# A change to a kernel

A Trainium2 kernel in Tile for eight cores. Each change is traced through the code before it is run; then its result is given, and at the end why.

## The reference

~~~python
import numpy as np
import jax
import jax.numpy as jnp
def _softmax(x, axis=-1):
    return jax.nn.softmax(x, axis=axis)
def _gelu(x):
    return jax.nn.gelu(x, approximate=True)
def _silu(x):
    return jax.nn.silu(x)
def _sigmoid(x):
    return jax.nn.sigmoid(x)
def _layernorm(x, axis=-1, eps=1e-05):
    m = jnp.mean(x, axis=axis, keepdims=True)
    v = jnp.var(x, axis=axis, keepdims=True)
    return (x - m) / jnp.sqrt(v + eps)
def _scatter_add(tgt, idx, src, axis=0):
    return tgt.at[idx].add(src)
def _segment_sum(src, seg, n):
    return jax.ops.segment_sum(src, seg, n)
kernel_name = 'mk_adj_resnorm_d2_adj_r2_051084'
def setup_float32(seed: int=0):
    np.random.seed(seed)
    _w = jnp.asarray
    def _rec_inputs():
        import jax
        import jax.numpy as jnp
        _gk = jax.random.key(0)
        x = 7.22e-05 + 1 * jax.random.normal(jax.random.fold_in(_gk, 1), (128, 128, 512), jnp.float32)
        _w = (1.0 + jnp.arange(128, dtype=jnp.float32)) ** (-0.5)
        _w = _w / _w.mean()
        _pij = jnp.clip(0.125 * _w[:, None] * _w[None, :], 0.0, 1.0)
        _a = jax.random.uniform(jax.random.fold_in(_gk, 2), (128, 128, 128)) < _pij
        _a = jnp.logical_or(_a, jnp.swapaxes(_a, -1, -2))
        _a = jnp.logical_or(_a, jnp.eye(128, dtype=bool))
        _af = _a.astype(jnp.float32)
        _af = _af * jax.random.uniform(jax.random.fold_in(_gk, 3), (128, 128, 128), jnp.float32, 0.05, 4.42607)
        adj = _af
        return (x, adj)
    x, adj = _rec_inputs()
    def _L0_gnn_setup():
        import jax, jax.numpy as jnp
        import numpy as np
        NUM_HEADS = 16
        key = jax.random.key(0)
        ks = jax.random.split(key, 7)
        B, N, D = (16, 256, 512)
        return {'x': jax.random.normal(ks[0], (B, N, D), dtype=jnp.float32), 'spatial_encoding': jax.random.normal(ks[1], (B, N, N), dtype=jnp.float32), 'edge_encoding': jax.random.normal(ks[2], (B, N, N), dtype=jnp.float32), 'Wq': jax.random.normal(ks[3], (D, D), dtype=jnp.float32) * D ** (-0.5), 'Wk': jax.random.normal(ks[4], (D, D), dtype=jnp.float32) * D ** (-0.5), 'Wv': jax.random.normal(ks[5], (D, D), dtype=jnp.float32) * D ** (-0.5), 'Wo': jax.random.normal(ks[6], (D, D), dtype=jnp.float32) * D ** (-0.5)}
    _L0_gnn_all = _L0_gnn_setup()
    _L0_gnn_in = {k: v for k, v in _L0_gnn_all.items() if k in ('Wq', 'Wk', 'Wv', 'Wo')}
    del _L0_gnn_all
    def _L1_gnn_setup():
        import jax, jax.numpy as jnp
        import numpy as np
        B, N, H, E = (64, 256, 512, 4)
        BN_EPS = 1e-05
        key = jax.random.key(0)
        ks = jax.random.split(key, 6)
        x = jax.random.normal(ks[0], (B, N, H), dtype=jnp.float32)
        adj = jax.random.uniform(ks[1], (B, N, N), dtype=jnp.float32)
        stdv = 1.0 / np.sqrt(H)
        expert_w = jax.random.uniform(ks[2], (E, H, H), minval=-stdv, maxval=stdv, dtype=jnp.float32)
        r_std = 1.0 / np.sqrt(H)
        router_w = jax.random.uniform(ks[3], (H, E), minval=-r_std, maxval=r_std, dtype=jnp.float32)
        router_b = jax.random.uniform(ks[4], (E,), minval=-r_std, maxval=r_std, dtype=jnp.float32)
        bn_gamma = jnp.ones((E, H), dtype=jnp.float32)
        bn_beta = jnp.zeros((E, H), dtype=jnp.float32)
        return {'x': x, 'adj': adj, 'router_w': router_w, 'router_b': router_b, 'expert_w': expert_w, 'bn_gamma': bn_gamma, 'bn_beta': bn_beta}
    _L1_gnn_all = _L1_gnn_setup()
    _L1_gnn_in = {k: v for k, v in _L1_gnn_all.items() if k in ('router_w', 'router_b', 'expert_w', 'bn_gamma', 'bn_beta')}
    del _L1_gnn_all
    return {'x': x, 'adj': adj, 'L0_gnn_Wq': _L0_gnn_in['Wq'], 'L0_gnn_Wk': _L0_gnn_in['Wk'], 'L0_gnn_Wv': _L0_gnn_in['Wv'], 'L0_gnn_Wo': _L0_gnn_in['Wo'], 'L1_gnn_router_w': _L1_gnn_in['router_w'], 'L1_gnn_router_b': _L1_gnn_in['router_b'], 'L1_gnn_expert_w': _L1_gnn_in['expert_w'], 'L1_gnn_bn_gamma': _L1_gnn_in['bn_gamma'], 'L1_gnn_bn_beta': _L1_gnn_in['bn_beta']}
def reference_float32(x, adj, L0_gnn_Wq, L0_gnn_Wk, L0_gnn_Wv, L0_gnn_Wo, L1_gnn_router_w, L1_gnn_router_b, L1_gnn_expert_w, L1_gnn_bn_gamma, L1_gnn_bn_beta):
    import jax
    import jax.numpy as jnp
    def _L0_gnn_ref(x, spatial_encoding, edge_encoding, Wq, Wk, Wv, Wo):
        import jax, jax.numpy as jnp
        import numpy as np
        NUM_HEADS = 16
        B, N, D = x.shape
        H = NUM_HEADS
        hd = D // H
        scale = D ** (-0.5)
        def split_heads(t):
            return t.reshape(B, N, H, hd).transpose(0, 2, 1, 3)
        q = split_heads(x @ Wq.T)
        k = split_heads(x @ Wk.T)
        v = split_heads(x @ Wv.T)
        bias = (spatial_encoding + edge_encoding)[:, None]
        a = jnp.einsum('bhnd,bhmd->bhnm', q, k) * scale + bias
        row_nonzero = jnp.any(a != 0, axis=-1, keepdims=True)
        a = jnp.where(row_nonzero, a, -jnp.inf)
        p = jax.nn.softmax(a, axis=-1)
        p = jnp.where(jnp.isnan(p), 0.0, p)
        o = jnp.einsum('bhnm,bhmd->bhnd', p, v)
        o = o.transpose(0, 2, 1, 3).reshape(B, N, D)
        return o @ Wo.T
    def _L1_gnn_ref(x, adj, router_w, router_b, expert_w, bn_gamma, bn_beta):
        import jax, jax.numpy as jnp
        import numpy as np
        B, N, H, E = (64, 256, 512, 4)
        BN_EPS = 1e-05
        scores = x.mean(axis=1) @ router_w + router_b
        top1 = jnp.argmax(scores, axis=-1)
        n_exp = expert_w.shape[0]
        W = expert_w[top1]
        support = jnp.einsum('bnh,bhk->bnk', x, W)
        out = jnp.einsum('bnm,bmk->bnk', adj, support)
        s = jax.ops.segment_sum(out.sum(axis=1), top1, num_segments=n_exp)
        ss = jax.ops.segment_sum((out * out).sum(axis=1), top1, num_segments=n_exp)
        cnt = jax.ops.segment_sum(jnp.ones_like(top1, dtype=out.dtype), top1, num_segments=n_exp) * out.shape[1]
        cnt = jnp.maximum(cnt, 1.0)[:, None]
        mean = s / cnt
        var = ss / cnt - mean * mean
        m = mean[top1][:, None, :]
        inv = jax.lax.rsqrt(var[top1][:, None, :] + BN_EPS)
        y = (out - m) * inv * bn_gamma[top1][:, None, :] + bn_beta[top1][:, None, :]
        return jax.nn.relu(y)
    x = _layernorm(x + _L0_gnn_ref(x, adj, adj, L0_gnn_Wq, L0_gnn_Wk, L0_gnn_Wv, L0_gnn_Wo), axis=-1)
    x = _layernorm(x + _L1_gnn_ref(x, adj, L1_gnn_router_w, L1_gnn_router_b, L1_gnn_expert_w, L1_gnn_bn_gamma, L1_gnn_bn_beta), axis=-1)
    return x
_drawn_inputs = setup_float32
def setup_float32(seed=0):
    import zlib
    import numpy as np
    out = dict(_drawn_inputs(seed))
    spreads = {'L1_gnn_bn_gamma': (1.0, 0.2), 'L1_gnn_bn_beta': (0.0, 0.1)}
    factors = {}
    for name, (base, spread) in spreads.items():
        noise = np.random.default_rng([zlib.crc32(name.encode()), seed]).standard_normal(out[name].shape)
        drawn = base * np.exp(spread * noise) if base else spread * noise
        out[name] = jnp.asarray(drawn.astype(out[name].dtype))
    for name, factor in factors.items():
        out[name] = (out[name] * factor).astype(out[name].dtype)
    return out
def setup_inputs():
    return {k: jnp.asarray(v).astype(jnp.bfloat16) for k, v in setup_float32(0).items()}
def reference(**inputs):
    out = reference_float32(**{k: v.astype(jnp.float32) for k, v in inputs.items()})
    return jax.tree.map(lambda v: v.astype(jnp.bfloat16), out)
~~~

## The kernel

This version passes the check below. Lines that stand in the diff are not repeated here, as marked.

~~~python
from contextlib import nullcontext
from concourse import mybir
import concourse.bass as bass
from concourse.masks import make_identity
from concourse.libnrt import PhysicalAddress, logical_to_physical_core_id
from concourse.replica_groups import get_dma_mask_from_physical
F32 = mybir.dt.float32
BF = mybir.dt.bfloat16
I32 = mybir.dt.int32
ACT = mybir.ActivationFunctionType
OP = mybir.AluOpType
AX = mybir.AxisListType
NB = 16
G = 4
NH = 16
HD = 32
D = 512
N = 128
PIECES = (1,) * 16
SCALE = D ** -0.5
GROUPS = [list(range(8))]
def input_shard_spec():
    c = ("core_a", "core_b", "hbm")
    return {"x": (c, None, None), "adj": (c, None, None)}
def kernel(tc, ins, outs):
    nc = tc.nc
    x_d, adj_d, out_d = ins["x"], ins["adj"], outs[0]
    with tc.sbuf_pool(name="per", bufs=1) as per:
        x1 = [per.tile([128, D], BF, name=f"x1_{b}") for b in range(NB)]
        ob = [per.tile([128, D], BF, name=f"ob_{b}") for b in range(NB)]
# ... lines 31 to 60 stand in the diff
        tc.sbuf_pool(name="wk", bufs=2) as wk,
        tc.sbuf_pool(name="sm", bufs=4) as sm,
        tc.psum_pool(name="pw", bufs=7) as pw,
        tc.psum_pool(name="pst", bufs=1) as pst,
    ):
        xs = []
        adj = []
        wn = {}
        wT = {}
        for nm in ("Wq", "Wk", "Wv", "Wo"):
            wn[nm] = c1.tile([128, 4, D], BF, name=f"n{nm}")
            wT[nm] = c1.tile([128, 4, D], BF, name=f"t{nm}")
        ew = c1.tile([128, 4 * 4 * D], BF, name="ew")
        rw = c1.tile([128, 4, 4], BF, name="rw")
        rb = c1.tile([128, 4], BF, name="rb")
# ... lines 76 to 82 stand in the diff
        adj_all = c1.tile([128, NB, N], BF, name="adj_all")
        def load_x(g):
            t = c1.tile([128, G, D], BF, name=f"x_{g}")
            sl = slice(g * G, g * G + G)
            if g == 0:
                for i in range(G):
                    nc.sync.dma_start(out=t[:, i, :], in_=x_d[i])
            else:
                nc.sync.dma_start(out=t[:], in_=x_d[sl].rearrange("b n d -> n b d"))
            nc.sync.dma_start(out=adj_all[:, sl, :], in_=adj_d[sl].rearrange("b n m -> n b m"))
            for i in range(G):
                xs.append(t[:, i, :])
                adj.append(adj_all[:, g * G + i, :])
        def load_w(nm, eng):
            eng.dma_start(out=wn[nm][:], in_=ins["L0_gnn_" + nm].rearrange("(c p) i -> p c i", p=128))
        load_w("Wq", nc.scalar)
        load_x(0)
        load_w("Wk", nc.scalar)
        load_w("Wv", nc.scalar)
        load_w("Wo", nc.scalar)
        load_x(1)
        with nc.allow_non_contiguous_dma("small parameter loads"):
            nc.sync.dma_start(out=rw[:], in_=ins["L1_gnn_router_w"].rearrange("(c p) e -> p c e", p=128))
            nc.sync.dma_start(out=rb[:], in_=ins["L1_gnn_router_b"][:].partition_broadcast(128))
        load_x(2)
        load_x(3)
        for e in range(4):
            nc.sync.dma_start(out=ew[:, e * 2048:(e + 1) * 2048].rearrange("p (c k) -> p c k", c=4),
                              in_=ins["L1_gnn_expert_w"][e].rearrange("(c p) k -> p c k", p=128))
        with nc.allow_non_contiguous_dma("small parameter loads"):
            for e in range(4):
                nc.sync.dma_start(out=gam[:, e, :], in_=ins["L1_gnn_bn_gamma"][e].rearrange("(c p) -> p c", p=128))
# ... lines 115 to 121 stand in the diff
            for e in range(4):
                nc.gpsimd.memset(io4[:, g, e:e + 1], float(e - 4))
        nc.gpsimd.memset(o1[:], 1.0)
        nc.gpsimd.tensor_scalar(out=rbm[:], in0=rb[:], scalar1=1.0 / 128, scalar2=None, op0=OP.mult)
        def transpose_w(nm):
            for ic in range(4):
                pt = pw.tile([128, D], BF, name="pt", tag="w")
# ... lines 129 to 135 stand in the diff
        xaT, qT, kT, pt_, ot_, zT_ = {}, {}, {}, {}, {}, {}
        def xT(b):
            g, i = divmod(b, G)
            if i == 0:
                xaT[g] = wk.tile([128, 4, G * N], BF, name="xaT", bufs=3)
            pt = pw.tile([128, 5, N], BF, name="pt", tag="w")
            for c in range(4):
                nc.tensor.transpose(pt[:, c, :], xs[b][:, c * 128:(c + 1) * 128], ident[:])
            nc.tensor.transpose(pt[:, 4, :], adj[b], ident[:])
            nc.vector.tensor_copy(xaT[g][:, :, i * N:(i + 1) * N], pt[:, 0:4, :])
            nc.vector.tensor_copy(aT[:, b, :], pt[:, 4, :])
            nc.scalar.activation(E[:, b, :], aT[:, b, :], ACT.Exp, scale=2.0)
        def qk(g, c, which):
            dst, nm = ((qT, "Wq"), (kT, "Wk"))[which]
            if c == 0:
                dst[g] = wk.tile([128, 4, G * N], BF, name="qT" if which == 0 else "kT")
            pp = pw.tile([128, D], F32, name="pp", tag="w")
            for k in range(4):
                nc.tensor.matmul(pp[:], wT[nm][:, k, c * 128:(c + 1) * 128], xaT[g][:, k, :], start=(k == 0), stop=(k == 3))
            nc.scalar.copy(dst[g][:, c, :], pp[:])
        def vproj(b):
            g, i = divmod(b, G)
            v = vt[b % 4]
            pv = pw.tile([128, D], F32, name="pv", tag="w")
            for k in range(4):
                nc.tensor.matmul(pv[:], xaT[g][:, k, i * N:(i + 1) * N], wT["Wv"][:, k, :], start=(k == 0), stop=(k == 3))
            nc.scalar.copy(v[:, :, 0:HD], pv[:].rearrange("p (h d) -> p h d", h=NH))
        def scores(b):
            g, i = divmod(b, G)
            sl = slice(i * N, (i + 1) * N)
            s4 = [pw.tile([128, 4, N], F32, name=f"s{j}", tag="w") for j in range(4)]
            for c in range(4):
                for j in range(4):
                    pr = slice(32 * j, 32 * j + 32)
                    nc.tensor.matmul(s4[j][:, c, :], kT[g][pr, c, sl], qT[g][pr, c, sl], start=True, stop=True, skip_group_check=True)
            p = pt_[b] = wk.tile([128, NH, N], BF, name="p", bufs=3)
            for j in range(4):
                nc.scalar.activation(p[:, j * 4:j * 4 + 4, :], s4[j][:], ACT.Exp, scale=SCALE)
            for half in range(2):
                hs = slice(half * 8, half * 8 + 8)
                nc.vector.tensor_tensor(out=p[:, hs, :], in0=p[:, hs, :], in1=E[:, b, :].unsqueeze(1).to_broadcast([128, 8, N]), op=OP.mult)
        def pv(b):
            p, v = pt_[b], vt[b % 4]
            ot = ot_[b] = wk.tile([128, NH, HD], BF, name="ot")
            for hf in range(2):
                o = pw.tile([128, 8, HD + 1], F32, name="o", tag="w")
                for q in range(8):
                    h = hf * 8 + q
                    nc.tensor.matmul(o[:, q, :], p[:, (h % 4) * 4 + h // 4, :], v[:, h, :], start=True, stop=True, skip_group_check=True)
                rs = rsall[:, b, hf * 8:hf * 8 + 8].unsqueeze(2)
                nc.vector.reciprocal(rs, o[:, :, HD:HD + 1])
                nc.vector.tensor_tensor(out=ot[:, hf * 8:hf * 8 + 8, :], in0=o[:, :, 0:HD], in1=rs.to_broadcast([128, 8, HD]), op=OP.mult)
        def oTr(b):
            otf = ot_[b][:].rearrange("p h d -> p (h d)")
            po = pw.tile([128, 4, N], BF, name="po", tag="w")
            for c in range(4):
                nc.tensor.transpose(po[:, c, :], otf[:, c * 128:(c + 1) * 128], ident[:])
            oT = ot_[b] = wk.tile([128, 4, N], BF, name="oT")
            nc.vector.tensor_copy(oT[:], po[:])
        def wo_ln(b, pe_res=False):
            oT = ot_[b]
            pa = pw.tile([128, D], F32, name="pa", tag="w")
            if pe_res:
                nc.tensor.matmul(pa[:], ident[:], xs[b], start=True, stop=False)
            for c in range(4):
                nc.tensor.matmul(pa[:], oT[:, c, :], wT["Wo"][:, c, :], start=(c == 0 and not pe_res), stop=(c == 3))
            if pe_res:
                h_ = pa
            else:
                h_ = wk.tile([128, D], F32, name="h_")
                nc.vector.tensor_tensor(out=h_[:], in0=pa[:], in1=xs[b], op=OP.add)
            bs = sm.tile([128, 6], F32, name="bs")
            nc.vector.bn_stats(bs[:], h_[:])
            mv = sm.tile([128, 2], F32, name="mv")
            nc.vector.bn_aggr(mv[:], bs[:])
            ve = sm.tile([128, 1], F32, name="ve")
            nc.gpsimd.tensor_scalar(out=ve[:], in0=mv[:, 1:2], scalar1=1e-5, scalar2=None, op0=OP.add)
            rstd = sm.tile([128, 1], F32, name="rstd")
            nc.gpsimd.tensor_tensor(out=rstd[:], in0=ve[:], in1=mhalf[:], op=OP.pow)
            nc.vector.tensor_scalar(out=x1[b][:], in0=h_[:], scalar1=mv[:, 0:1], scalar2=rstd[:], op0=OP.subtract, op1=OP.mult)
        def attn_safe(b):
            g, i = divmod(b, G)
            sl = slice(i * N, (i + 1) * N)
            v = vt[b % 4]
            ot = ot_[b] = wk.tile([128, NH, HD], BF, name="ot")
            a2 = wk.tile([128, N], F32, name="a2", bufs=1)
            nc.vector.tensor_scalar(out=a2[:], in0=adj[b], scalar1=2.0, scalar2=None, op0=OP.mult)
            for j in range(4):
                s4 = pw.tile([128, 4, N], F32, name="s4", tag="w")
                pr = slice(32 * j, 32 * j + 32)
                for c in range(4):
                    nc.tensor.matmul(s4[:, c, :], qT[g][pr, c, sl], kT[g][pr, c, sl], start=True, stop=True, skip_group_check=True)
                lg = wk.tile([128, 4, N], F32, name="lg", bufs=1)
                nc.vector.scalar_tensor_tensor(out=lg[:], in0=s4[:], scalar=SCALE, in1=a2[:].unsqueeze(1).to_broadcast([128, 4, N]),
                                               op0=OP.mult, op1=OP.add)
                mx = sm.tile([128, 4, 1], F32, name="mx_s")
                mn = sm.tile([128, 4, 1], F32, name="mn_s")
                nc.vector.tensor_reduce(out=mx[:], in_=lg[:], axis=AX.X, op=OP.max)
                nc.vector.tensor_reduce(out=mn[:], in_=lg[:], axis=AX.X, op=OP.min)
                nc.vector.tensor_tensor(out=lg[:], in0=lg[:], in1=mx[:].to_broadcast([128, 4, N]), op=OP.subtract)
                nc.vector.tensor_tensor(out=mx[:], in0=mx[:], in1=mn[:], op=OP.subtract)
                nz = sm.tile([128, 4, 1], F32, name="nz_s")
                nc.vector.tensor_scalar(out=nz[:], in0=mn[:], scalar1=0.0, scalar2=None, op0=OP.not_equal)
                nc.vector.tensor_scalar(out=mx[:], in0=mx[:], scalar1=0.0, scalar2=None, op0=OP.not_equal)
                nc.vector.tensor_tensor(out=nz[:], in0=nz[:], in1=mx[:], op=OP.max)
                pe_ = wk.tile([128, 4, N], BF, name="pe_", bufs=1)
                nc.scalar.activation(pe_[:], lg[:], ACT.Exp)
                sr = sm.tile([128, 4, 1], F32, name="sr_s")
                nc.vector.tensor_reduce(out=sr[:], in_=pe_[:], axis=AX.X, op=OP.add)
                nc.vector.reciprocal(sr[:], sr[:])
                nc.vector.tensor_tensor(out=sr[:], in0=sr[:], in1=nz[:], op=OP.mult)
                pT = pw.tile([128, 4, N], BF, name="pT", tag="w")
                for c in range(4):
                    nc.tensor.transpose(pT[:, c, :], pe_[:, c, :], ident[:])
                ps = wk.tile([128, 4, N], BF, name="ps", bufs=1)
                nc.vector.tensor_copy(ps[:], pT[:])
                o = pw.tile([128, 4, HD + 1], F32, name="o_s", tag="w")
                for c in range(4):
                    nc.tensor.matmul(o[:, c, :], ps[:, c, :], v[:, c * 4 + j, :], start=True, stop=True, skip_group_check=True)
                nc.vector.tensor_tensor(out=ot[:].rearrange("p (c j) d -> p j c d", j=4)[:, j], in0=o[:, :, 0:HD], in1=sr[:].to_broadcast([128, 4, HD]), op=OP.mult)
        def guard():
            bad = c1.tile([128, 2, NB * NH], F32, name="bad")
            rf = rsall[:].rearrange("p b h -> p (b h)")
            lo, hi = (1 - 1e-5) / 128, (1 + 1e-5) / 128
            nc.gpsimd.tensor_scalar(out=bad[:, 0, :], in0=rf, scalar1=2.0 ** -100, scalar2=2.0 ** 30, op0=OP.max, op1=OP.min)
            nc.gpsimd.tensor_scalar(out=bad[:, 1, :], in0=rf, scalar1=lo, scalar2=hi, op0=OP.max, op1=OP.min)
            nc.vector.tensor_tensor(out=bad[:, 0, :], in0=bad[:, 0, :], in1=rf, op=OP.not_equal)
            nc.vector.tensor_tensor(out=bad[:, 1, :], in0=bad[:, 1, :], in1=rf, op=OP.is_equal)
            b2 = sm.tile([128, 2], F32, name="b2")
            nc.vector.tensor_reduce(out=b2[:, 0:1], in_=bad[:], axis=AX.XY, op=OP.add)
            nc.vector.tensor_reduce(out=b2[:, 1:2], in_=amx[:], axis=AX.X, op=OP.max)
            nc.vector.tensor_scalar(out=b2[:, 1:2], in0=b2[:, 1:2], scalar1=13.5, scalar2=None, op0=OP.is_gt)
# ... lines 268 to 274 stand in the diff
        def guard_E(g):
            nc.vector.tensor_reduce(out=amx[:, g:g + 1], in_=aT[:, g * G:g * G + G, :].rearrange("p b n -> p (b n)"),
                                    axis=AX.X, op=OP.max, apply_absolute_value=True)
        R = 2
        pr_, xh_ = {}, {}
        def rA(b0):
            pr = pr_[b0] = pw.tile([128, R, 8], F32, name="pr", tag="w")
            for i in range(R):
                for c in range(4):
                    nc.tensor.matmul(pr[:, i, c:c + 1], x1[b0 + i][:, c * 128:(c + 1) * 128], o128[:], start=True, stop=True, skip_group_check=True)
            xh = sm.tile([128, R, 4], BF, name="xh")
            nc.vector.tensor_copy(xh[:], pr[:, :, 0:4])
            xl = sm.tile([128, R, 4], BF, name="xl")
            nc.vector.tensor_tensor(out=xl[:], in0=pr[:, :, 0:4], in1=xh[:], op=OP.subtract)
            xh_[b0] = xh, xl
        def rB(b0):
            pr = pr_[b0]
            for i in range(R):
                nc.tensor.matmul(pr[:, i, 4:8], o1[:], rbm[:], start=True, stop=False, skip_group_check=True)
                for q, src in enumerate(xh_[b0]):
                    for c in range(4):
                        nc.tensor.matmul(pr[:, i, 4:8], src[:, i, c:c + 1].to_broadcast([128, 128]), rw[:, c, :],
                                         start=False, stop=(q == 1 and c == 3), skip_group_check=True)
            sl = slice(b0, b0 + R)
            mx = sm.tile([128, R, 1], F32, name="mx")
            nc.vector.tensor_reduce(out=mx[:], in_=pr[:, :, 4:8], axis=AX.X, op=OP.max)
            eq = sm.tile([128, R, 4], F32, name="eq")
            nc.vector.tensor_tensor(out=eq[:], in0=pr[:, :, 4:8], in1=mx[:].to_broadcast([128, R, 4]), op=OP.is_ge)
            nc.vector.tensor_tensor(out=eq[:], in0=eq[:], in1=io4[:, 0:R, :], op=OP.mult)
# ... lines 304 to 310 stand in the diff
        def zt(b):
            pz = pw.tile([128, 4, N], F32, name="pz", tag="w")
            for c in range(4):
                nc.tensor.matmul(pz[:, c, :], x1[b][:, c * 128:(c + 1) * 128], aT[:, b, :], start=True, stop=True, skip_group_check=True)
            zT_[b] = wk.tile([128, 4, N], BF, name="zT", bufs=9)
            nc.scalar.copy(zT_[b][:], pz[:])
        def moe(b):
            ev = nc.tensor.value_load(idx_i[0:1, b:b + 1], min_val=0, max_val=3)
            pu = pw.tile([128, D], F32, name="pu", tag="w")
            for c in range(4):
                nc.tensor.matmul(pu[:], zT_[b][:, c, :], ew[:, bass.ds(ev * 2048 + c * 512, 512)], start=(c == 0), stop=(c == 3))
            sq = sq_[b] = wk.tile([128, D], BF, name="sq", bufs=7)
            if b < NB - 3:
                nc.scalar.copy(ob[b][:], pu[:])
                nc.scalar.activation(sq[:], ob[b][:], ACT.Square)
            else:
# ... lines 327 to 351 stand in the diff
            for g in range(NB // G):
                for i in range(G):
                    xT(g * G + i)
                for c in range(4):
                    qk(g, c, 0)
                    qk(g, c, 1)
                for b in range(g * G, g * G + G):
                    vproj(b)
                    attn_safe(b)
                    oTr(b)
                    wo_ln(b)
                    if b % R == R - 1:
                        router(b - R + 1)
# ... lines 365 to 376 stand in the diff
            transpose_w("Wq")
            for c in range(4):
                qk(0, c, 0)
            transpose_w("Wk")
            for c in range(4):
                qk(0, c, 1)
            transpose_w("Wv")
            vproj(0)
            transpose_w("Wo")
            for b in range(G, 2 * G):
                xT(b)
            def on(f, b, *a):
                if 0 <= b < NB:
                    f(b, *a)
            LZ, LM = 3, 8
            for t in range(NB - 1):
                g, i = divmod(t, G)
                scores(t)
                on(wo_ln, t - 2)
                if t < NB - G:
                    qk(g + 1, i, 0)
                on(pv, t - 1)
                on(vproj, t + 1)
                on(xT, t + 2 * G)
                if t < NB - G:
                    qk(g + 1, i, 1)
                if t >= LZ and (t - LZ) % R == R - 1:
# ... lines 404 to 440 stand in the diff
            stats(13)
            moe(14)
            moe(15)
            stats(14)
            stats(15)
# ... lines 446 to 454 stand in the diff
        tc.sbuf_pool(name="w2", bufs=3) as w2,
# ... lines 456 to 473 stand in the diff
        sd = c2.tile([128, 4, 4], F32, name="sd")
        nc.scalar.activation(sd[:], var[:], ACT.Sqrt, bias=eps[:])
        nc.vector.reciprocal(sd[:], sd[:])
        A = c2.tile([128, 4, 4], BF, name="A")
        Bt = c2.tile([128, 4, 4], F32, name="Bt")
        Bb = c2.tile([128, 4, 4], BF, name="Bb")
# ... lines 480 to 508 stand in the diff
            else:
                y = w2.tile([128, D], BF, name="y")
                nc.scalar.activation(y[:], t[:], ACT.Relu)
                nc.vector.tensor_tensor(out=r[:], in0=y[:], in1=x1[b][:], op=OP.add)
            bs = w2.tile([128, 6], F32, name="bs")
            nc.vector.bn_stats(bs[:], r[:])
            mv = w2.tile([128, 2], F32, name="mv")
            nc.vector.bn_aggr(mv[:], bs[:])
            s2 = w2.tile([128, 1], F32, name="s2")
            nc.scalar.activation(s2[:], mv[:, 1:2], ACT.Sqrt, bias=eps[:])
            nc.vector.reciprocal(s2[:], s2[:])
            j, i = slot[b]
            nc.vector.tensor_scalar(out=res[j][:, i, :], in0=r[:], scalar1=mv[:, 0:1], scalar2=s2[:], op0=OP.subtract, op1=OP.mult)
        n_p = len(PIECES)
        with tc.collective(replica_groups=GROUPS, shared_outs=[l[:] for l in land], sems=n_p) as cc:
            for arm in tc.SwitchCoreId([mybir.EngineType.Pool, mybir.EngineType.SP], n=256):
                rank = arm.logical % 8
                base = arm.logical - rank
                if rank == 0:
                    cc.wait_entry_barrier(synchronizes=[l[:] for l in land])
                    b0 = 0
                    for j, w in enumerate(PIECES):
                        tot = 0
                        for r_ in range(1, 8):
                            sp = logical_to_physical_core_id(base + r_, arm.node_id_4)
                            tot += bin(get_dma_mask_from_physical(sp, arm.pa.phys)).count("1")
                        cc.wait_inc(cc.sems[j], tot, acquire=[land[j][:]])
                        nc.sync.dma_start(out=out_d[b0:b0 + w].rearrange("b n d -> n b d"), in_=res[j][:])
                        assert w == 1
                        nc.sync.dma_start(out=out_d[:].rearrange("(r b) n d -> n r b d", b=NB)[:, 1:8, b0, :], in_=land[j][:, :, 0, :])
                        b0 += w
                else:
                    t_ = PhysicalAddress.from_phys(logical_to_physical_core_id(base, arm.node_id_4), arm.node_id_4)
                    mask = get_dma_mask_from_physical(arm.pa.phys, t_.phys)
# ... lines 543 to 551 stand in the diff
~~~

## The check

Each version is built for the chip and then run in the instruction-level simulator with its race detector on. The run must end, and the outputs must be finite and agree with the reference within bounds. A version can fail by a data race, a semaphore race, a deadlock, NaN or inf, wrong values, a read of memory that it has not written, or a refusal by the build. The simulator fills memory that was never written with NaN and refuses most reads of bytes that still belong to an earlier tile. Tile gives a tile its slot at its first write; tiles of one tag take their slots in the order in which the code first writes them, while other ready work may be reordered; a deadlock over slots is found when the kernel is built.

## Change 1, to the kernel above

~~~diff
--- before.py
+++ after.py
@@ -31,30 +31,21 @@
         ident = per.tile([128, 128], BF, name="ident")
         make_identity(nc, ident[:])
         idx_i = per.tile([128, NB], I32, name="idx_i")
-        stat_sb = per.tile([8, 517], F32, name="stat_sb")
+        stat_sb = per.tile([128, 37], F32, name="stat_sb")
         flag = per.tile([1, 1], I32, name="flag")
         gam = per.tile([128, 4, 4], BF, name="gam")
         bet = per.tile([128, 4, 4], BF, name="bet")
-        gat = per.tile([64, 517], F32, name="gat")
-        sel1 = per.tile([64, 8], F32, name="sel1")
-        o64 = per.tile([64, 128], F32, name="o64")
+        gat = per.tile([128, 8, 37], F32, name="gat")
         eps = per.tile([128, 1], F32, name="eps")
-        nc.gpsimd.memset(o64[:], 16.0)
         nc.gpsimd.memset(eps[:], 1e-5)
-        nc.vector.tensor_reduce(out=sel1[:], in_=per_ident_view(nc, per), axis=AX.X, op=OP.add)
         nc.gpsimd.memset(stat_sb[:], 0.0)
-        selc = per.tile([128, 128], F32, name="selc")
-        nc.gpsimd.memset(selc[:], 0.0)
-        for q in range(4):
-            nc.gpsimd.affine_select(out=selc[:, 0:8], in_=selc[:, 0:8], compare_op=OP.not_equal, fill=1.0, base=-32 * q,
-                                    pattern=[[-1, 8]], channel_multiplier=1)
         for safe in (False, True):
             if safe:
                 rv = nc.values_load(flag[0:1, 0:1], min_val=0, max_val=1)
             with tc.If(rv != 0) if safe else nullcontext():
-                phase1(tc, nc, ins, x1, ob, ident, idx_i, stat_sb, gam, bet, gat, selc, safe)
-                phase2(tc, nc, out_d, x1, ob, ident, idx_i, gam, bet, gat, sel1, o64, eps, None if safe else flag)
-def phase1(tc, nc, ins, x1, ob, ident, idx_i, stat_sb, gam, bet, gat, selc, safe):
+                phase1(tc, nc, ins, x1, ob, ident, idx_i, stat_sb, gam, bet, gat, safe)
+                phase2(tc, nc, out_d, x1, ob, ident, idx_i, gam, bet, gat, eps, None if safe else flag)
+def phase1(tc, nc, ins, x1, ob, ident, idx_i, stat_sb, gam, bet, gat, safe):
     x_d, adj_d = ins["x"], ins["adj"]
     with (
         tc.sbuf_pool(name="c1", bufs=1) as c1,
@@ -76,7 +67,7 @@
         io4 = c1.tile([128, G, 4], F32, name="io4")
         mhalf = c1.tile([128, 1], F32, name="mhalf")
         o128 = c1.tile([128, 1], BF, name="o128")
-        ohall = c1.tile([128, NB, 136], BF, name="ohall")
+        ohall = c1.tile([128, NB, 4], BF, name="ohall")
         rbm = c1.tile([128, 4], BF, name="rbm")
         o1 = c1.tile([128, 128], BF, name="o1")
         vt = [c1.tile([128, NH, HD + 1], BF, name=f"v{i}") for i in range(4)]
@@ -115,7 +106,6 @@
                 nc.sync.dma_start(out=bet[:, e, :], in_=ins["L1_gnn_bn_beta"][e].rearrange("(c p) -> p c", p=128))
         nc.gpsimd.memset(mhalf[:], -0.5)
         nc.gpsimd.memset(o128[:], 1.0 / 128)
-        nc.gpsimd.memset(ohall[:], 0.0)
         for v in vt:
             nc.gpsimd.memset(v[:, :, HD:HD + 1], 1.0)
         for g in range(G):
@@ -129,7 +119,7 @@
                 for oc in range(4):
                     nc.tensor.transpose(pt[:, oc * 128:(oc + 1) * 128], wn[nm][:, oc, ic * 128:(ic + 1) * 128], ident[:])
                 nc.vector.tensor_copy(wT[nm][:, ic, :], pt[:])
-        st = pst.tile([128, D], F32, name="st")
+        st = pst.tile([128, 4, 2, 4], F32, name="st")
         aT = c1.tile([128, NB, N], BF, name="aT")
         rsall = c1.tile([128, NB, NH], F32, name="rsall")
         E = c1.tile([128, NB, N], BF, name="E")
@@ -268,7 +258,7 @@
             nc.vector.tensor_tensor(out=b2[:, 0:1], in0=b2[:, 0:1], in1=b2[:, 1:2], op=OP.add)
             pf = pw.tile([1, 1], F32, name="pf", tag="w")
             nc.tensor.matmul(pf[:], b2[:, 0:1], o1f[:], start=True, stop=True)
-            nc.vector.tensor_copy(stat_sb[0:1, 516:517], pf[:])
+            nc.vector.tensor_copy(stat_sb[0:1, 36:37], pf[:])
         amx = c1.tile([128, NB // G], F32, name="amx")
         o1f = c1.tile([128, 1], F32, name="o1f")
         nc.gpsimd.memset(o1f[:], 1.0)
@@ -304,7 +294,7 @@
             am = sm.tile([128, R, 1], F32, name="am")
             nc.vector.tensor_reduce(out=am[:], in_=eq[:], axis=AX.X, op=OP.min)
             nc.vector.tensor_scalar(out=idx_i[:, sl], in0=am[:].rearrange("p g o -> p (g o)"), scalar1=4.0, scalar2=3.0, op0=OP.add, op1=OP.min)
-            nc.vector.tensor_tensor(out=ohall[:, sl, 4:8], in0=io4[:, 0:R, :], in1=am[:].to_broadcast([128, R, 4]), op=OP.is_equal)
+            nc.vector.tensor_tensor(out=ohall[:, sl, :], in0=io4[:, 0:R, :], in1=am[:].to_broadcast([128, R, 4]), op=OP.is_equal)
         def router(b0):
             rA(b0)
             rB(b0)
@@ -327,25 +317,14 @@
                 nc.vector.tensor_copy(ob[b][:], pu[:])
                 nc.scalar.activation(sq[:], pu[:], ACT.Square)
         sq_ = {}
-        def stats4(b0):
-            for off, src in ((4, ob), (0, sq_)):
-                for j in range(4):
-                    b = b0 + j
-                    nc.tensor.matmul(st[32 * j:32 * j + 32, :], ohall[:, b, off:off + 32], src[b][:], start=(b0 == 0 and off == 4),
-                                     stop=(b0 == NB - 8 and off == 0), skip_group_check=True, tile_position=(0, 32 * j))
-        def combine():
-            stS = wk.tile([128, D], F32, name="stS", bufs=1)
-            nc.vector.tensor_copy(stS[:], st[:])
-            nc.tensor.matmul(st[:], selc[:], stS[:], start=True, stop=False, skip_group_check=True)
         def stats(b):
-            nc.tensor.matmul(st[:], ohall[:, b, 4:132], ob[b][:], start=False, stop=False, skip_group_check=True)
-            nc.tensor.matmul(st[:], ohall[:, b, 0:128], sq_[b][:], start=False, stop=(b == NB - 1), skip_group_check=True)
+            for q, src in enumerate((ob[b], sq_[b])):
+                for c in range(4):
+                    nc.tensor.matmul(st[:, c, q, :], src[:, c * 128:(c + 1) * 128], ohall[:, b, :], start=(b == 0), stop=(b == NB - 1),
+                                     skip_group_check=True)
         def finish():
-            cnt = sm.tile([128, 4], F32, name="cnt")
-            nc.vector.tensor_reduce(out=cnt[:], in_=ohall[:, :, 4:8].rearrange("p b e -> p e b"), axis=AX.X, op=OP.add)
-            nc.vector.tensor_copy(stat_sb[:, 512:516], cnt[0:8, :])
-            nc.vector.tensor_copy(stat_sb[:, 0:256], st[0:8, 0:256])
-            nc.scalar.copy(stat_sb[:, 256:512], st[0:8, 256:512])
+            nc.vector.tensor_reduce(out=stat_sb[:, 32:36], in_=ohall[:].rearrange("p b e -> p e b"), axis=AX.X, op=OP.add)
+            nc.vector.tensor_copy(stat_sb[:, 0:32].rearrange("p (c t e) -> p c t e", c=4, t=2), st[:])
         def safe_order():
             for nm in ("Wq", "Wk", "Wv", "Wo"):
                 transpose_w(nm)
@@ -365,12 +344,7 @@
                         for a in range(b - R + 1, b + 1):
                             zt(a)
                             moe(a)
-                            if a >= NB - G:
-                                stats(a)
-                if g < NB // G - 1:
-                    stats4(g * G)
-                if g == NB // G - 2:
-                    combine()
+                            stats(a)
         def fast_order():
             for b in range(G):
                 xT(b)
@@ -404,37 +378,39 @@
                     router(t - LZ - R + 1)
                 on(zt, t - LZ)
                 on(moe, t - LM)
-                if t - LM - 2 >= 0 and (t - LM - 2) % G == G - 1:
-                    stats4(t - LM - 2 - G + 1)
+                on(stats, t - LM - 1)
                 on(oTr, t - 1)
                 if i == G - 1:
                     guard_E(g)
             scores(15)
             wo_ln(13, True)
             moe(7)
+            stats(6)
             pv(14)
             moe(8)
+            stats(7)
             pv(15)
             oTr(14)
             zt(12)
             moe(9)
+            stats(8)
             oTr(15)
             wo_ln(14, True)
-            stats4(4)
             guard_E(3)
             rA(12)
             zt(13)
             wo_ln(15, True)
             moe(10)
+            stats(9)
             rB(12)
             moe(11)
+            stats(10)
             guard()
             zt(14)
             moe(12)
+            stats(11)
             rA(14)
             zt(15)
-            stats4(8)
-            combine()
             rB(14)
             moe(13)
             stats(12)
@@ -446,9 +422,9 @@
         (safe_order if safe else fast_order)()
         with tc.collective(replica_groups=GROUPS, shared_outs=[gat[:]], sems=1, alternate_barrier_sems=safe) as cc:
             finish()
-            inc = cc.remote_dma_broadcast_einops(gat[:], stat_sb[:], remote_sem=cc.sems[0], repeat="R p f -> S (R p) f")
+            inc = cc.remote_dma_broadcast_einops(gat[:], stat_sb[:], remote_sem=cc.sems[0], repeat="R p f -> S p R f")
             cc.wait_inc(cc.sems[0], inc, acquire=[gat[:]])
-def phase2(tc, nc, out_d, x1, ob, ident, idx_i, gam, bet, gat, sel1, o64, eps, flag):
+def phase2(tc, nc, out_d, x1, ob, ident, idx_i, gam, bet, gat, eps, flag):
     with (
         tc.sbuf_pool(name="c2", bufs=1) as c2,
         tc.sbuf_pool(name="land", bufs=1) as lp,
@@ -456,18 +432,14 @@
         tc.psum_pool(name="p2", bufs=1) as p2,
     ):
         land = [lp.tile([128, 7, w, D], BF, name=f"land{j}") for j, w in enumerate(PIECES)]
-        evs = [nc.vector.value_load(idx_i[0:1, b:b + 1], min_val=0, max_val=3) for b in range(NB)]
-        pC = p2.tile([128, 5], F32, name="pC")
-        nc.tensor.matmul(pC[:], o64[:], gat[:, 512:517], start=True, stop=True)
-        pS = p2.tile([128, 8, 4], F32, name="pS")
-        for c in range(4):
-            nc.tensor.matmul(pS[:, 2 * c:2 * c + 2, :].rearrange("p t e -> p (t e)"), gat[:, c * 128:(c + 1) * 128], sel1[:],
-                             start=True, stop=True, skip_group_check=True)
+        evs = [None if b < 2 else nc.vector.value_load(idx_i[0:1, b:b + 1], min_val=0, max_val=3) for b in range(NB)]
+        sums = c2.tile([128, 37], F32, name="sums")
+        nc.vector.tensor_reduce(out=sums[:], in_=gat[:].rearrange("p r f -> p f r"), axis=AX.X, op=OP.add)
         rc = c2.tile([128, 4], F32, name="rc")
-        nc.vector.tensor_scalar(out=rc[:], in0=pC[:, 0:4], scalar1=1.0, scalar2=None, op0=OP.max)
+        nc.vector.tensor_scalar(out=rc[:], in0=sums[:, 32:36], scalar1=float(N), scalar2=1.0, op0=OP.mult, op1=OP.max)
         nc.vector.reciprocal(rc[:], rc[:])
         m_ = c2.tile([128, 4, 2, 4], F32, name="m_")
-        nc.vector.tensor_tensor(out=m_[:].rearrange("p c t e -> p (c t) e"), in0=pS[:], in1=rc[:].unsqueeze(1).to_broadcast([128, 8, 4]), op=OP.mult)
+        nc.vector.tensor_tensor(out=m_[:].rearrange("p c t e -> p (c t) e"), in0=sums[:, 0:32].rearrange("p (q e) -> p q e", e=4), in1=rc[:].unsqueeze(1).to_broadcast([128, 8, 4]), op=OP.mult)
         var = c2.tile([128, 4, 4], F32, name="var")
         nc.vector.tensor_tensor(out=var[:], in0=m_[:, :, 0], in1=m_[:, :, 0], op=OP.mult)
         nc.vector.tensor_tensor(out=var[:], in0=m_[:, :, 1], in1=var[:], op=OP.subtract)
@@ -480,29 +452,34 @@
         nc.vector.tensor_tensor(out=A[:], in0=sd[:], in1=gam[:].rearrange("p e c -> p c e"), op=OP.mult)
         nc.vector.tensor_tensor(out=Bt[:], in0=m_[:, :, 0], in1=A[:], op=OP.mult)
         nc.vector.tensor_tensor(out=Bb[:], in0=bet[:].rearrange("p e c -> p c e"), in1=Bt[:], op=OP.subtract)
+        first = []
+        for b in range(2):
+            ev = nc.tensor.value_load(idx_i[0:1, b:b + 1], min_val=0, max_val=3)
+            for src in (A, Bb):
+                pt = p2.tile([128, D], F32, name="pt", tag="t", bufs=8)
+                for c in range(4):
+                    nc.tensor.matmul(pt[:, c * 128:(c + 1) * 128], src[:, c, bass.ds(ev, 1)].to_broadcast([128, 128]), ident[:],
+                                     start=True, stop=True, skip_group_check=True)
+                first.append(pt)
         tabs = []
         for q, src in enumerate((A, Bb)):
             tab = c2.tile([128, 4 * D], BF, name=f"tab{q}")
             for e in range(4):
-                pt = p2.tile([128, D], F32, name="pt", tag="t", bufs=6)
+                pt = p2.tile([128, D], F32, name="pt", tag="t", bufs=8)
                 for c in range(4):
                     nc.tensor.matmul(pt[:, c * 128:(c + 1) * 128], src[:, c, e:e + 1].to_broadcast([128, 128]), ident[:],
                                      start=True, stop=True, skip_group_check=True)
-                if e % 2:
-                    nc.vector.tensor_copy(tab[:, e * D:(e + 1) * D], pt[:])
-                else:
-                    nc.scalar.copy(tab[:, e * D:(e + 1) * D], pt[:])
+                nc.scalar.copy(tab[:, e * D:(e + 1) * D], pt[:])
             tabs.append(tab)
         tabA, tabB = tabs
         if flag is not None:
-            nc.vector.tensor_scalar(out=flag[:], in0=pC[0:1, 4:5], scalar1=0.0, scalar2=None, op0=OP.not_equal)
+            nc.vector.tensor_scalar(out=flag[:], in0=sums[0:1, 36:37], scalar1=0.0, scalar2=None, op0=OP.not_equal)
         res = [w2.tile([128, w, D], BF, name=f"res{j}", bufs=1) for j, w in enumerate(PIECES)]
         slot = [(j, i) for j, w in enumerate(PIECES) for i in range(w)]
         for b in range(NB):
-            ev = evs[b]
             t = w2.tile([128, D], BF, name="t") if b >= 2 else w2.tile([128, D], BF, name="t0", bufs=1)
-            nc.vector.tensor_tensor(out=t[:], in0=ob[b][:], in1=tabA[:, bass.ds(ev * D, D)], op=OP.mult)
-            nc.vector.tensor_tensor(out=t[:], in0=t[:], in1=tabB[:, bass.ds(ev * D, D)], op=OP.add)
+            nc.vector.tensor_tensor(out=t[:], in0=ob[b][:], in1=tabA[:, bass.ds(evs[b] * D, D)] if b >= 2 else first[2 * b][:], op=OP.mult)
+            nc.vector.tensor_tensor(out=t[:], in0=t[:], in1=tabB[:, bass.ds(evs[b] * D, D)] if b >= 2 else first[2 * b + 1][:], op=OP.add)
             r = w2.tile([128, D], BF, name="r")
             if b < 2:
                 nc.vector.scalar_tensor_tensor(out=r[:], in0=t[:], scalar=0.0, in1=x1[b][:], op0=OP.max, op1=OP.add)
@@ -543,9 +520,3 @@
                     for j in range(n_p):
                         cc.remote_dma(land[j][:, rank - 1], res[j][:], remote_sem=cc.sems[j], pid=t_.pnc,
                                       routing_id=t_.rid, dma_engine_mask=mask)
-def per_ident_view(nc, pool):
-    z = pool.tile([64, 8, 8], F32, name="selz")
-    nc.gpsimd.memset(z[:], 0.0)
-    nc.gpsimd.affine_select(out=z[:], in_=z[:], compare_op=OP.not_equal, fill=1.0, base=0,
-                            pattern=[[-1, 8], [-8, 8]], channel_multiplier=1)
-    return z[:]
~~~

### Trace

1. Hunks in order.
- Top: `stat_sb` becomes [128, 37], `gat` [128, 8, 37]; `sel1`, `o64`, `selc` and `per_ident_view` go.
- `ohall` becomes [128, NB, 4] and its memset goes.
- `st` becomes [128, 4, 2, 4] F32 in `pst`.
- The guard flag moves to column 36.
- `rB` writes all of `ohall[:, sl, :]`.
- `stats4` and `combine` go; `stats(b)` issues eight matmuls of four columns; `finish` is rewritten.
- Both orders call `stats` for every b.
- The broadcast pattern is now "R p f -> S p R f".
- phase2: a reduce over ranks replaces two matmul sets; `first` holds four PSUM tiles, tag "t" gets bufs=8, table copies are all ScalarE, and b = 0, 1 read `first`.

2. `ohall`: is every byte written before it is read, now that the memset is gone? `rB(b0)` writes rows b0 and b0+1 in full. In `fast_order` the call `router(t - LZ - R + 1)` first fires at t = 4 with b0 = 0. `rA(12)`/`rB(12)` and `rA(14)`/`rB(14)` finish rows 12 to 15. `stats(0)` comes at t = 9. All rows are written first. Each token partition carries the same one-hot row, because `pr` comes from broadcast stationary operands, so it is usable as a moving operand.

3. Does `stats` run once for each b? `on(stats, t - LM - 1)` gives b = 0 at t = 9 and b = 5 at t = 14. The tail adds 6, 7, 8, 9, 10, 11, then 12, 13, 14, 15. Each follows its `moe`: `moe(6)` is at t = 14 and `stats(6)` follows `moe(7)`. At most two or so `sq` tiles wait at once, against bufs=7. The safe order calls `stats(a)` directly after `moe(a)`. Coverage is complete.

4. Layout of one matmul: stationary `src[:, c*128:(c+1)*128]` is [128 tokens, 128 features] bf16, moving `ohall[:, b, :]` is [128, 4], and the output `st[:, c, q, :]` is [128, 4] F32. It computes per-feature sums per expert, as wanted. The whole `st` is 32 fp32, 128 bytes, in one bank and all four quadrants.

5. Accumulation flags: the line is `start=(b == 0), stop=(b == NB - 1)`, with q outer and c inner. Eight groups with disjoint columns share one bank and stay open from b = 0 to b = 15. The Trainium skill's PSUM page says a `first_mm` matmul clears the written bits, not the data, of the whole 2 KiB bank on the quadrants it writes. Does this matter here?
- b = 0, q = 0, c = 0: bits cleared, columns 0 to 3 written, their bits set.
- b = 0, q = 0, c = 1: start again, the whole bank's bits clear, columns 8 to 11 set. Columns 0 to 3 keep data but lose their bit.
- This repeats through q = 1, c = 3, which clears all and sets only columns 28 to 31.
- b = 1, q = 0, c = 0, start False: the bits of columns 0 to 3 are clear, so the matmul overwrites block 0's partial sum and sets the bits. The same happens for seven of the eight groups.
- b = 1, q = 1, c = 3: bits set, so it adds.
- b = 2, a middle b such as 8, and b = 15: bits are set everywhere, so all add.

Block 0 is therefore missing from all four mean sums and from the square sums of c = 0, 1, 2. Nothing reports it; `skip_group_check=True` is also set on these matmuls. The removed `stats4` had started each of the four quadrants only once, with the `off == 4` condition.

6. Does a later step hide this? `finish` reduces counts from `ohall` over all 16 b, so block 0 is counted. Phase2 forms `sums[:, 32:36] * 128` and divides by it. Every core drops its own block 0, so 8 of 128 graphs are missing from numerators but present in denominators. On average the sums come out 1/16 too small: the mean is about 6% low, the variance about 6% low when the mean is small, and `sd` about 3% low. An expert whose graphs include more of these blocks is worse. For c = 3 the square sum is whole while the mean is short. The factor reaches `A` and `Bb`, hence y, and the second layernorm cannot remove it because y is added to `x1` after the relu. The values remain finite, unless an expert's short square sum falls below its squared mean; for an expert that keeps its other graphs this is unlikely.

7. The other arithmetic: `finish` writes "p (c t e)" and phase2 reads "p (q e)" with q = 2c + t into `m_` "p (c t) e"; the orders match. Counts times `float(N)` with a max of 1.0 equal token counts. The flag: `guard` writes partition 0, column 36, the remaining partitions keep the memset zero, and phase2 reads `sums[0:1, 36:37]`. All 37 columns are written or zeroed.

8. Exchange: `gat` is [128, 8, 37], and the pattern places rank R's [128, 37] into `gat[:, R, :]`, so shapes agree, and `cc.wait_inc(cc.sems[0], inc, acquire=[gat[:]])` precedes the reduce. How the builder treats the strided destination is not visible in the printed code.

9. PSUM in phase2: tag "t" with eight 2 KiB tiles is 16 KiB, the whole of PSUM per partition, and `pC` and `pS` are gone. Tiles 0 to 3 are `first`, 4 to 7 table A, 8 to 11 table B. Can tile 8 wait for ever? Slots of tiles 4 to 7 are released by `nc.scalar.copy` into `tab`, which needs only its own matmuls; even a wait on `first[0]` ends, since the b = 0 multiply needs only `ob[0]` and `first[0]`. No cycle.

10. New operands: in b = 0, 1 the VectorE `tensor_tensor` takes `ob[b]` or `t` in SBUF and one PSUM tile, within the one-PSUM-input rule. `first[2 * b]` is A and `first[2 * b + 1]` is Bb, matching the append order. The dynamic `bass.ds(ev, 1)` is loaded by `nc.tensor.value_load`, the engine that uses it, and `evs[b]` is None only for b < 2. Each of the four matmuls per tile is a single-shot group, so their repeated starts lose nothing, unlike step 5. SBUF use shrinks in phase 1.

11. Weighing: step 5 is certain on every schedule, since b = 0 precedes b = 1 in TensorE's program order and the bits follow the flags. No build refusal, race or deadlock is seen ahead of it. The remaining doubt is whether a shift of a few percent in the normalisation falls inside the bounds, which are not printed. The forecast is finite but wrong outputs from the lost block 0 in the batch-norm sums.

Verdict before the run: it gives wrong values (chance of passing: 12 in 100).

### Result

The version gave wrong values.

~~~text
AssertionError: relative error 2.299378e-02 > 2e-2
assert 0.022993775817451684 < 0.02
~~~

## Trying a fix

Step 5 found it: each `start=(b == 0)` in `stats` clears the written bits of the other groups in `st`, so block 0 is lost. The message's 0.02299 against 0.02 is the few-percent shift of step 6. The bank needs one start, on the first matmul.

~~~diff
--- before.py
+++ after.py
@@ -321,5 +321,5 @@
             for q, src in enumerate((ob[b], sq_[b])):
                 for c in range(4):
-                    nc.tensor.matmul(st[:, c, q, :], src[:, c * 128:(c + 1) * 128], ohall[:, b, :], start=(b == 0), stop=(b == NB - 1),
+                    nc.tensor.matmul(st[:, c, q, :], src[:, c * 128:(c + 1) * 128], ohall[:, b, :], start=(b == 0 and q == 0 and c == 0), stop=(b == NB - 1),
                                      skip_group_check=True)
         def finish():
~~~

The single start clears the bits of the bank in all four quadrants. The other seven groups of b = 0 then overwrite stale data, and every later b adds. The new risk is order: the start must stay ahead of the rest. Those matmuls write the same bank of the tile `st`, so program order should hold. No space or count changes. A second numerical error hidden behind 0.02299 is possible but not seen. Chance of passing: 90 in 100.

The patched version passed the check.

The run confirms that one start, at `q == 0 and c == 0` of b = 0, is enough, and that no second fault stands behind it in the check; the patched version was not run on a chip. The patch cures the fault and gives up no part of the change. "so block 0 is lost" is too wide: the group c = 3, q = 1 kept it. No other printed place needs the same mend.

## Why change 1 failed

The deciding rule is on the Trainium skill's PSUM page: `first_mm` clears the bits of the bank, not only of the columns written, and a matmul without it overwrites where the bit is clear. Before the change these lines were protected: `stats4` started each quadrant once over all of its columns, and `combine` restarted the bank with one full-width matmul.

A chip would be harmed too: that page measures this on trn2 and says no error is raised.

The trace in hindsight. Step 5 decided it, walking the bank bit by bit, and it holds; step 6 gave the size. The result settles step 11's doubt about the unprinted bounds, and narrowly. It also bears out, for the simulator, step 8's open point about the strided broadcast and step 9's answer about slots, since the version was built and ran to the comparison. The trace named no second fault, and the patched version's pass shows none in this check.

To carry over. When a change splits a PSUM accumulation into several column groups of one bank that stay open together, count the start flags per bank and quadrant: after the first, each further start makes the earlier groups' next matmul overwrite their partial sums.
